# A change to a kernel

A Trainium2 kernel in raw Bass. Each change is traced through the code before it is run; then its result is given, and at the end why.

## The inputs

From the reference program:

~~~python
kernel_name = 'mk_perceiver_d1_seqx_r4_6a655e'
~~~

The reference program's inputs, by name, type and shape:

~~~text
x: float32 [32, 64, 256]
ctx_1024: float32 [32, 1601, 256]
L0_attn_Wr: float32 [256, 256]
L0_attn_Wk: float32 [256, 256]
L0_attn_Wv: float32 [256, 256]
L0_attn_Ww: float32 [256, 256]
L0_attn_Wo: float32 [256, 256]
L0_ffn_gate_w: float32 [8, 256]
L0_ffn_w1: float32 [8, 704, 256]
L0_ffn_w2: float32 [8, 256, 704]
L0_ffn_w3: float32 [8, 704, 256]
L0_ffn_sw1: float32 [704, 256]
L0_ffn_sw2: float32 [256, 704]
L0_ffn_sw3: float32 [704, 256]
~~~

## The kernel

This version passes the check below. Parts that the changes do not touch are left out, as marked.

~~~python
from contextlib import ExitStack
import numpy as np
import concourse.bass as bass
from concourse import mybir
F32 = mybir.dt.float32
F16 = mybir.dt.float16
BF16 = mybir.dt.bfloat16
I32 = mybir.dt.int32
U32 = mybir.dt.uint32
ALU = mybir.AluOpType
ACT = mybir.ActivationFunctionType
AX = mybir.AxisListType
P = 128
B, T, D = 32, 64, 256
N = 1601
KC = D // P
TILES = B * T // P
SEGS = 8
L = -(-N // SEGS)
GB = P // SEGS
GROUPS = B // GB
STEPS = T + SEGS - 1
SLOTS = STEPS + 1
W = L + 1
BIG = 5e22
QC = 2 * L
QUARTERS = SEGS // 2
HC = 2 * QC
UNITS = QUARTERS * TILES
GUNITS = UNITS // GROUPS
GTILES = TILES // GROUPS
LOADS = 2 * TILES
LATE_UNIT = GUNITS + 18
CT = -(-N // P)
CTH = -(-CT // 2)
# ... lines 36 to 39 left out
CH = 512
CHUNKS = B * T // CH
CTILES = CH // P
E, HID = 8, 704
HH = HID // 2
HC3 = -(-HH // P)
FULL = HH // P
CB = 4
# ... lines 48 to 55 left out
EPS_RMS = float(np.finfo(np.float32).eps)
MID = N + 1
LW = L + 1
DISTS = 4
TIE = 2.0 ** -36
# ... lines 61 to 63 left out
CODE_SLOTS = STEPS + 1
HALF_RSQRT_MAGIC = float(0x5F3759DF - 0x00800000)
QUADS = P // 32
SETS = GB // QUADS
LEFT = [(lane - SETS) % 32 for lane in range(32)]
RIGHT = [(lane + SETS) % 32 for lane in range(32)]
FIRST_LANE = [lane % SETS for lane in range(32)]
LOADED_WITH = {1: 0, 3: 2, 5: 4, 7: 6}
# ... lines 72 to 84 stand in the diff
    return ap.to_broadcast([n if k == at else s for k, s in enumerate(ap.shape)])
class Tally:
    def __init__(self):
        self.n = 0
    def __call__(self, by=1):
        self.n += by
        return self.n
def interleave(main, other, each):
    for n, _ in enumerate(main):
        for _ in range(each(n)):
            next(other, None)
    run(other)
# ... lines 97 to 116 left out
def chain(*parts):
    for part in parts:
        yield from part
# ... lines 120 to 131 left out
def code_width(q):
    return min(CB, STEPS - q * CB)
def scan_value(g, step):
    return g * STEP_INCS + 2 + 3 * step
def half_steps(q, h):
    return range(q * CB + 2 * h, min(STEPS, q * CB + 2 * h + 2))
def code_halves(n):
    q, at = n // CB - 1, n % CB
    if n == STEPS:
        return [(CODES - 1, 0), (CODES - 1, 1)]
    return [(q, at - 1)] if q >= 0 and at in (1, 2) and n < STEPS else []
def bar_halves(n):
    q, at = n // CB - 1, n % CB
    if n == STEPS:
        return [(CODES - 2, 1), (CODES - 1, 0), (CODES - 1, 1)]
# ... lines 147 to 152 stand in the diff
    return n % ROWS_RING if n < 2 * B // GROUPS else (n - 2 * B // GROUPS) % ROWS_RING2
def rows_before(n):
    return max((m for m in range(n) if rows_slot(m) == rows_slot(n)), default=None)
def rows_value(n):
    return sum(16 if m // 2 % 2 == 0 else 32 for m in range(n + 1) if rows_slot(m) == rows_slot(n))
# ... lines 158 to 183 left out
UNIT_OF = {unit: FIRST[n] + j for n, r in enumerate(RUNS) for j, unit in enumerate(r)}
def build(nc, x, ctx_nat, ctx_tr, wr_t, wk, wv_t, ww_t, wo_t, gate_t, w1_t, w3_t, w2_t, out):
    stack = ExitStack()
    with stack:
        sem = lambda name: stack.enter_context(nc.semaphore(name))
        psum = [stack.enter_context(nc.psum_tensor(f"bank{i}", [P, 512], F32)) for i in range(8)]
        latents2 = nc.dram_tensor("latents2", (B * T, D), F32).ap()
        kept_terms = nc.dram_tensor("kept_terms", (P, CT * P), F16).ap()
        spaced = nc.dram_tensor("spaced", (P, LANE), F32).ap()
        returned = nc.dram_tensor("returned", (2 * B * T + 2 + MOE_TILES * P, D), F32).ap()
        cursor = [nc.sbuf_base + (-nc.sbuf_base) % 32]
        def place(name, free, dt=F32):
            size = int(np.prod(free)) * mybir.dt.size(dt)
            at = cursor[0]
            cursor[0] += size + (-size) % 32
            assert cursor[0] <= nc.sbuf_usable_end, (name, cursor[0], nc.sbuf_usable_end)
            return nc.alloc_sbuf_tensor_at(name, [P] + list(free), dt, offset=at)
        def zone(size):
            at = cursor[0]
            cursor[0] += size + (-size) % 32
            return at
        ident = place("ident", [P])
        ones = place("ones", [P])
        before = place("before", [P])
        blocks = place("blocks", [P])
        row2 = place("row2", [LW], F16)
        lane_i = place("lane_i", [1], I32)
        seg_i = place("seg_i", [1], I32)
        seg, shift_rows, tiny = place("seg", [1]), place("shift_rows", [1]), place("tiny", [1])
# ... lines 213 to 215 left out
        inject = place("inject", [STEPS])
        after = cursor[0]
        cursor[0] = inject_at
        goal = place("goal", [MOE_TILES], U32)
        cursor[0] = after
        expert_io = place("expert_io", [GB])
        bb = place("bb", [TILES])
        threshold_at = cursor[0]
        threshold = [place(f"threshold{g}", [SLOTS]) for g in range(GROUPS)]
        after = cursor[0]
        cursor[0] = threshold_at
# ... lines 227 to 229 left out
        cursor[0] = after
        lane_b, pick, own = place("lane_b", [1], I32), place("pick", [SEGS]), place("own", [GB], F16)
# ... lines 232 to 239 left out
        after = cursor[0]
        cursor[0] = passed_at
        row1 = place("row1", [L])
        cursor[0] = after
        rms, rms2, rooting = place("rms", [CTILES]), place("rms2", [CTILES]), place("rooting", [1])
# ... lines 245 to 252 left out
        TABLE = SLOTS * W * 4
        PATH = ROWS_RING * CTH * D * 4 + 3 * CTH * P * 4 + GB * T * 2 + CT * P * 2
        HALF_TILES = 2 * (2 * HH + HC3 * P) * 4
        table_at = [zone(max(TABLE, PATH + HALF_TILES)), zone(TABLE)]
        work_at = cursor[0]
        W_UP, W_DN = 2 * KC * HID * 4, 2 * HC3 * D * 4
        end_at = nc.sbuf_usable_end // 32 * 32
        kept_at = end_at - (W_UP + W_DN + 2 * KC * CH * 4)
        def at(offset):
            cursor[0] = offset
        at(lat_at)
        latT = place("latT", [KC, B * T])
        table, code = [], []
        for g in range(GROUPS):
            at(table_at[g])
            table.append(place(f"table{g}", [SLOTS, W]))
            at(table_at[g])
            code.append(place(f"code{g}", [SLOTS, W], BF16))
        at(table_at[1])
        lat, latn = place("lat", [TILES, D]), [place(f"latn{i}", [CTILES, D]) for i in range(2)]
        more_ctxT = [place(f"ctxT{i}", [2, KC, HC]) for i in (2, 3)]
# ... lines 274 to 283 stand in the diff
        less, tie = place("less", [P]), place("tie", [P], BF16)
        align_end = work_at + 6 * CB * L * 4 - 2624
        assert cursor[0] <= align_end
        contexts_at = cursor[0]
        col_min.append(place("col_min2", [CB, L]))
        stays.append(place("stays2", [CB, LW], BF16))
        assert cursor[0] <= align_end
        at(contexts_at)
# ... lines 292 to 298 left out
        at(table_at[0])
        on_path = [place(f"on_path{i}", [CTH, P]) for i in range(3)]
        path_terms, row_terms = place("path_terms", [GB, T], F16), place("row_terms", [CT * P], F16)
# ... lines 302 to 357 left out
        tile_no, place_no, token_no = place("tile_no", [MOE_TILES], F16), place("place_no", [P], F16), place("token_no", [TILES], F16)
        tile_of_i, place_of_i = place("tile_of_i", [TILES, 2], I32), place("place_of_i", [TILES, 2], I32)
        tile_of, place_of = place("tile_of", [TILES, 2], F16), place("place_of", [TILES, 2], F16)
        at_place = [place(f"at_place{i}", [CTILES, P], F16) for i in range(4)]
        in_tile = [place(f"in_tile{i}", [CTILES, MOE_TILES], F16) for i in range(4)]
        assert cursor[0] <= kept_at
        early = (align_end - table_at[1]) // W_UP
        built, set_up = sem("built"), sem("set_up")
        lat_in = [sem(f"lat_in{c}") for c in range(CHUNKS)]
        ln, ln_root = sem("ln"), sem("ln_root")
        bb_done, lat_crossed, lat_turned = sem("bb_done"), sem("lat_crossed"), sem("lat_turned")
        ctx_in = [sem(f"ctx_in{i}") for i in range(4)]
        cleared, squared, ctx_read, product = sem("cleared"), sem("squared"), sem("ctx_read"), sem("product")
        z_dve, z_act, rooted, refined = sem("z_dve"), sem("z_act"), sem("rooted"), sem("refined")
        slope_dve, slope_act, left_over, dist_done = (sem(n) for n in ("slope_dve", "slope_act", "left_over", "dist_done"))
        dist_out = [sem(f"dist_out{i}") for i in range(DISTS)]
        filled, padded, third_clear = sem("filled"), sem("padded"), sem("third_clear")
        table_in = [sem(f"table_in{c}") for c in range(ROW_CHUNKS)]
# ... lines 376 to 381 stand in the diff
            sem(n) for n in ("weighed", "folded", "masked", "rows_read", "added"))
        rec_in, shared_in, up_in, dn_in = sem("rec_in"), sem("shared_in"), sem("up_in"), sem("dn_in")
        ks_found, ks_done = sem("ks_found"), sem("ks_done")
        h_crossed, h_turned, projected, gated, decayed, valued = (
            sem(n) for n in ("h_crossed", "h_turned", "projected", "gated", "decayed", "valued"))
        scaled, kv_done, scanned, mixed, mixed2 = (sem(n) for n in ("scaled", "kv_done", "scanned", "mixed", "mixed2"))
        rms_found, rms_in, rms_root, rms_done = sem("rms_found"), sem("rms_in"), sem("rms_root"), sem("rms_done")
        attended, x_added = sem("attended"), sem("x_added")
        latents2_out = sem("latents2_out")
        h2_crossed, h2_turned, gate_found, gate_own, gate_exp, exped = (
            sem(n) for n in ("h2_crossed", "h2_turned", "gate_found", "gate_own", "gate_exp", "exped"))
        slots_built, slots_own, counted, hot, placed, order_known = (
            sem(n) for n in ("slots_built", "slots_own", "counted", "hot", "placed", "order_known"))
        src_in = [sem(f"src_in{i}") for i in range(3)]
        src_crossed, src_turned = sem("src_crossed"), sem("src_turned")
        second_in = sem("second_in")
        upped, silued, hid_done, hid_crossed, hid_turned, downed, y_done = (
            sem(n) for n in ("upped", "silued", "hid_done", "hid_crossed", "hid_turned", "downed", "y_done"))
        y_out = [sem(f"y_out{i}") for i in range(2)]
        back_in = [sem(f"back_in{c}") for c in range(CHUNKS)]
# ... lines 402 to 408 stand in the diff
        counts, totals = psum[5][:, 0:TILES * E], psum[5][:, TILES * E:2 * TILES * E]
        places = [psum[5][:, 2 * TILES * E + k * MOE_TILES:2 * TILES * E + (k + 1) * MOE_TILES] for k in range(2)]
        def path_bank(part):
            return psum[2 + part]
        def code_rows(g, q, h):
            steps = half_steps(q, h)
            return code[g][:, steps[0]:steps[-1] + 1, 0:L]
        def shared_x(t, k):
            return h2T[t // CTILES % 2][:, k, t % CTILES * P:(t % CTILES + 1) * P]
        def gpsimd_program(e):
            heads = blocks[:, :].rearrange("p (h c) -> p h c", c=HD)
            iota = lambda tile_, pattern, first, step: e.iota(
                tile_, pattern, base=first, channel_multiplier=step, allow_small_or_imprecise_dtypes=True)
            e.memset(ident[:, :], 0.0).then_inc(built, 1)
            e.wait_ge(built, 1)
            e.affine_select(out=ident[:, :], in_=ident[:, :], compare_op=ALU.not_equal, fill=1.0, base=0,
                            pattern=[[-1, P]], channel_multiplier=1).then_inc(built, 1)
            e.iota(lane_i[:, :], [[0, 1]], base=0, channel_multiplier=1).then_inc(built, 1)
            iota(row1[:, :], [[1, L]], 1, 0).then_inc(built, 1)
            iota(inject[:, :], [[1, STEPS]], 0, 0).then_inc(built, 1)
            iota(expert_io[:, :], [[1, GB]], 0, 0).then_inc(built, 1)
            e.memset(blocks[:, :], 1.0).then_inc(built, 1)
            e.wait_ge(built, 7)
            e.affine_select(out=heads, in_=heads, compare_op=ALU.is_ge, fill=0.0, base=0,
                            pattern=[[-HD, P // HD], [0, HD]], channel_multiplier=1).then_inc(built, 1)
            e.wait_ge(built, 8)
            e.affine_select(out=heads, in_=heads, compare_op=ALU.is_ge, fill=0.0, base=HD - 1,
# ... lines 436 to 438 left out
            e.affine_select(out=before[:, :], in_=before[:, :], compare_op=ALU.is_gt, fill=0.0, base=0,
                            pattern=[[1, P]], channel_multiplier=-1).then_inc(built, 1)
            e.memset(ones[:, :], 1.0).then_inc(built, 1)
            e.memset(tiny[:, :], 1e-30).then_inc(built, 1)
            e.memset(magic[:, :], HALF_RSQRT_MAGIC).then_inc(built, 1)
# ... lines 444 to 449 stand in the diff
            e.memset(far[0:PADS, :], BIG).then_inc(filled, 1)
            for i in range(DISTS):
# ... lines 452 to 464 stand in the diff
            iota(tile_io[:, :], [[1, MOE_TILES]], 0, 0).then_inc(slots_built, 1)
            iota(tile_no[:, :], [[1, MOE_TILES]], 0, 0).then_inc(slots_built, 1)
            iota(place_no[:, :], [[1, P]], 0, 0).then_inc(slots_built, 1)
            iota(token_no[:, :], [[P, TILES]], 1, 1).then_inc(slots_built, 1)
            iota(spare_no[:, :], [[P, MOE_TILES]], 2 * B * T + 2, 1).then_inc(slots_built, 1)
            iota(half_io[:, :, :], [[1, 2 * MIXED]], 2 * PLAIN, 0).then_inc(slots_built, 1)
            iota(up_row[:, :], [[P, KC]], 0, 1).then_inc(slots_built, 1)
            iota(dn_row[:, :, :], [[HH, 2], [P, HC3]], 0, 1).then_inc(slots_built, 1)
            def load_source(k):
                e.indirect_dma_start(
                    out=src[k % 3][:, :], out_offset=None, in_=latents2[:, :],
                    in_offset=bass.IndirectOffsetOnAxis(ap=order[:, TILE_AT[k]:TILE_AT[k] + 1], axis=0)).then_inc(src_in[k % 3], 16)
            e.wait_ge(order_known, 5)
            e.wait_ge(latents2_out, 16 * CHUNKS)
# ... lines 479 to 488 left out
            def fetch(j, out, source, rows):
                e.indirect_dma_start(out=out, out_offset=None, in_=source.rearrange("e r n -> (e r) n"),
                                     in_offset=bass.IndirectOffsetOnAxis(ap=rows, axis=0)).then_inc(second_in, 16)
# ... lines 492 to 518 left out
        def vector_program(e):
            ln_n, gate_n, slot_n = Tally(), Tally(), Tally()
            e.wait_ge(built, BUILT)
            e.tensor_scalar(seg_i[:, :], lane_i[:, :], SETS.bit_length() - 1, SEGS - 1, ALU.logical_shift_right,
                            ALU.bitwise_and).then_inc(set_up, 1)
            e.wait_ge(set_up, 1)
            e.tensor_copy(seg[:, :], seg_i[:, :]).then_inc(set_up, 1)
            e.wait_ge(set_up, 2)
            e.tensor_scalar(start[:, :], seg[:, :], 0.0, BIG, ALU.is_gt, ALU.mult).then_inc(set_up, 1)
# ... lines 528 to 540 stand in the diff
                    e.bn_stats(stats[:, t + 1, :], from_[:, t + 1, :]).then_inc(ln, 1)
                    e.wait_ge(ln, ln_n())
                    e.bn_aggr(mv[:, t, :], stats[:, t, :]).then_inc(ln, 1)
                    e.wait_ge(ln, ln_n())
                    e.bn_aggr(mv[:, t + 1, :], stats[:, t + 1, :]).then_inc(ln, 1)
# ... lines 546 to 573 left out
            def latents(c):
                e.wait_ge(lat_in[c], 16)
                if c >= 2:
                    e.wait_ge(lat_turned, 2 * (c - 1))
                yield from layer_norm(c, lat[:, c * CTILES:(c + 1) * CTILES, :], latn[c % 2])
                yield
# ... lines 580 to 596 left out
            def distance_correct(u):
                i, nq = u % 2, unit_rows(u)
                zi, sl = z[i][:, 0:nq], slope[i][:, 0:nq]
                if u >= LATE_UNIT:
                    e.wait_ge(slope_act, u + 1 - GUNITS)
# ... lines 602 to 606 left out
                else:
                    e.wait_ge(slope_act, u + 1 - GUNITS)
# ... lines 609 to 618 left out
            def first_distances():
                distance_bias(0)
                yield
                for u in range(GUNITS):
                    distance_left(u)
                    if u:
                        distance_add(u - 1)
                    distance_slope(u)
                    if u + 1 < GUNITS:
                        distance_bias(u + 1)
                    distance_correct(u)
                    yield
                distance_add(u)
# ... lines 632 to 648 left out
            def code_stays(g, q):
# ... lines 650 to 653 left out
                e.tensor_tensor(stays[i][:, 0:n, 0:L], tb[:, k0:k0 + n, 0:L], tb[:, k0:k0 + n, 1:W],
                                ALU.is_gt).then_inc(stayed, 1)
            def code_final(g, q):
# ... lines 657 to 659 left out
                rows = code[g][:, k0:k0 + n, 0:LW]
                e.tensor_tensor(rows, stays[i][:, 0:n, :], rows, ALU.subtract).then_inc(coded, 1)
            def align(g):
                tb, places_ = table[g], MINIMA[g]
                if g:
                    e.wait_ge(product, UNITS)
                    e.wait_ge(squared, UNITS)
                    e.memset(stays[2][:, :, L:LW], 0.0).then_inc(third_clear, 1)
# ... lines 668 to 674 stand in the diff
                    if step:
                        e.wait_ge(step_done, scan_value(g, step - 1))
                        e.stream_shuffle(cur[:, 0:1], prev[:, L:W], LEFT).then_inc(step_done, 1)
                    if at == 0 and q >= places_:
                        e.wait_ge(gapped, half_count(g, q - places_, 1))
                    e.tensor_tensor(low, prev[:, 1:W], prev[:, 0:L], ALU.min).then_inc(step_done, 1)
                    if at == 0 and q >= 1:
                        code_stays(g, q - 1)
                    if at == 1 and q >= places_:
                        code_final(g, q - places_)
                    first = start[:, 0:1] if step == 0 else cur[:, 0:1]
                    e.wait_ge(step_done, scan_value(g, step) - 1)
                    e.tensor_tensor_scan(cur[:, 1:W], low, cur[:, 1:W], first, ALU.min, ALU.add).then_inc(step_done, 1)
# ... lines 688 to 695 left out
                e.memset(th[:, STEPS:SLOTS], 2.0 * N + 1).then_inc(back_done, 1)
                done()
                for step in range(STEPS - 1, -1, -1):
                    old, new = th[:, step + 1:step + 2], th[:, step:step + 1]
                    e.wait_ge(back_done, done.n)
                    e.stream_shuffle(beyond[:, L:LW], old, RIGHT).then_inc(back_done, 1)
# ... lines 702 to 706 left out
                    e.tensor_tensor_reduce(passed[:, :], beyond[:, :], code[g][:, step, 0:LW], 1.0, -60000.0, ALU.add,
                                           ALU.max, new).then_inc(back_done, 1)
                    done()
                    if step >= T:
                        e.wait_ge(back_done, done.n)
                        e.tensor_tensor(new, new, inject[:, step:step + 1], ALU.max).then_inc(back_done, 1)
                        done()
                    yield
                assert done.n == BACK_INCS * (g + 1)
                e.wait_ge(back_done, done.n)
                path_features(g)
            def row_features():
                n = Tally()
                e.tensor_scalar(lane_b[:, :], lane_i[:, :], SETS - 1, QUADS.bit_length() - 1, ALU.bitwise_and,
                                ALU.logical_shift_left).then_inc(shaped, 1)
# ... lines 722 to 728 stand in the diff
                e.scalar_tensor_tensor(pick_c[:, :], pick[:, 4:5], -64.0, pick[:, 5:6], ALU.mult, ALU.subtract).then_inc(shaped, 1)
# ... lines 730 to 757 stand in the diff
                lim, lohi, low, sums = (beyond[:, 0:T + 1], beyond[:, T + 1:2 * T + 1], beyond[:, 2 * T + 1:3 * T + 1],
                                        passed[:, 0:T])
                e.stream_shuffle(lim, threshold[g][:, 0:T + 1], FIRST_LANE).then_inc(termed, 1)
                e.wait_ge(termed, n())
                e.tensor_scalar(lim, lim, 1.0, -1.0 - MID, ALU.max, ALU.add).then_inc(termed, 1)
                e.wait_ge(termed, n())
                e.tensor_tensor(lohi, beyond[:, 0:T], beyond[:, 1:T + 1], ALU.mult).then_inc(termed, 1)
                e.tensor_scalar(sums, beyond[:, 0:T], pick[:, 0:1], pick_c[:, 0:1], ALU.mult, ALU.add).then_inc(termed, 1)
                e.wait_ge(termed, n(2))
                e.tensor_scalar(high[:, :], lohi, 1.0 / 64, None, ALU.mult).then_inc(termed, 1)
                e.scalar_tensor_tensor(sums, beyond[:, 1:T + 1], pick[:, 1:2], sums, ALU.mult, ALU.add).then_inc(termed, 1)
                e.wait_ge(termed, n(2))
                e.scalar_tensor_tensor(low, high[:, :], -64.0, lohi, ALU.mult, ALU.add).then_inc(termed, 1)
                e.scalar_tensor_tensor(sums, high[:, :], pick[:, 2:3], sums, ALU.mult, ALU.subtract).then_inc(termed, 1)
                e.wait_ge(termed, n(2))
                e.scalar_tensor_tensor(feature[:, :], low, pick[:, 3:4], sums, ALU.mult, ALU.add).then_inc(termed, 1)
# ... lines 774 to 779 left out
            def add_rows(pairs):
                for pair in pairs:
# ... lines 782 to 786 left out
                    e.tensor_tensor(xr[:, pair, :], xr[:, pair, :], psum[pair % 2][:, 0:D], ALU.add).then_inc(added, 1)
                    yield
            def recurrence(c):
# ... lines 790 to 800 left out
                for oc in range(KC):
# ... lines 802 to 804 left out
                    e.memset(decay[:, 0:CH:T], 0.0).then_inc(scaled, 1)
# ... lines 806 to 816 left out
                e.tensor_scalar(rms[:, :], psum[4][:, 0:CTILES], 1.0 / D, EPS_RMS, ALU.mult, ALU.add).then_inc(rms_in, 1)
# ... lines 818 to 906 left out
            def last_recurrence():
                c, t0 = CHUNKS - 1, TILES - CTILES
                first = [2 * UNIT_OF["shared", t] for t in range(8, 12)]
# ... lines 910 to 958 left out
            def tile_experts():
# ... lines 960 to 974 left out
                e.tensor_scalar(tile_expert[:, 0:PLAIN], tile_io[:, 0:PLAIN], float(E - 1), None, ALU.min).then_inc(slots_own, 1)
# ... lines 976 to 982 left out
            def slots():
                flat = lambda tile_: tile_[:, :, :].rearrange("p t e -> p (t e)")
                e.wait_ge(back_done, BACK_INCS * GROUPS)
# ... lines 986 to 988 left out
                e.wait_ge(gate_own, GATE_OWN * CHUNKS)
# ... lines 990 to 998 left out
                e.tensor_scalar(upto_half[:, :], incl[:, :, TILES - 1], float(HALF - 1), None, ALU.add).then_inc(slots_own, 1)
# ... lines 1000 to 1012 left out
                e.tensor_scalar(own_end[:, :], parts_f[:, 0, :], float(P), None, ALU.mult).then_inc(slots_own, 1)
# ... lines 1014 to 1016 left out
                e.tensor_tensor(is_single[:, :, :], base[:, :, :], bc(own_end[:, :], TILES, 1), ALU.is_ge).then_inc(slots_own, 1)
# ... lines 1018 to 1028 left out
                e.tensor_tensor(is_single[:, :, :], is_single[:, :, :], bc(further[:, :], TILES, 1), ALU.mult).then_inc(slots_own, 1)
# ... lines 1030 to 1048 left out
                e.wait_ge(latents2_out, 16 * CHUNKS)
# ... lines 1050 to 1064 left out
                e.wait_ge(placed, 2 * CHUNKS)
# ... lines 1066 to 1078 left out
            def add_shares():
                for n, t in enumerate(SHARES):
                    e.wait_ge(back_in[t // CTILES], 16)
                    e.wait_ge(y_done, UNIT_OF["shared", t if t in (12, 13) else 11] + 1)
                    for k in range(2):
                        e.scalar_tensor_tensor(xr[:, t, :], back[:, t, k, :], weight[:, t, k:k + 1], xr[:, t, :], ALU.mult,
                                               ALU.add).then_inc(shared_added, 1)
                        if k == 0:
# ... lines 1087 to 1093 stand in the diff
                       behind_second)
            run(add_rows(range(8, 12)))
            run(together(recurrence(2), add_rows(range(12, 16))))
            last_recurrence()
            run(experts(RUNS[3]))
            interleave(experts(RUNS[4]), add_shares(), lambda n: 0 if n < 2 else 2 if n < 6 else 3)
        def scalar_program(e):
            def latents(c):
                for _ in range(2):
                    yield
                e.wait_ge(ln, LN_INCS * c + 2 * CTILES + 1)
                e.activation(ln_a[:, :], ln_b[:, :], ACT.Sqrt).then_inc(ln_root, 1)
# ... lines 1106 to 1112 stand in the diff
                    t = c * CTILES + 2 * h
# ... lines 1114 to 1119 stand in the diff
                nq, i = unit_rows(u), u % 2
                e.wait_ge(ctx_in[ctx_slot(n)], ctx_value(n))
                if u >= 2:
                    e.wait_ge(product, u - 1)
                e.activation(sq[i][:, :, :, 0:nq], ctxT[ctx_slot(n)][:, :, :, q * QC:q * QC + nq],
                             ACT.Square).then_inc(squared, 1)
            def distance_roots(u):
                pair, i, nq = u // QUARTERS, u % 2, unit_rows(u)
                zi, ri = z[i][:, 0:nq], root[i][:, 0:nq]
                if u < GUNITS:
                    e.wait_ge(z_dve, u + 1)
                else:
                    e.wait_ge(product, u + 1)
                    e.wait_ge(dist_done, u - 1)
                    e.activation(zi, psum[u % 3][:, 0:nq], ACT.Relu, bias=bb[:, pair:pair + 1]).then_inc(z_act, 1)
                    e.wait_ge(z_act, u - GUNITS + 1)
                e.activation(ri, zi, ACT.Sqrt, bias=tiny[:, 0:1]).then_inc(rooted, 1)
                e.wait_ge(rooted, 2 * u + 1)
                e.activation(root2[i][:, 0:nq], ri, ACT.Square).then_inc(rooted, 1)
                if u >= GUNITS:
                    e.wait_ge(rooted, 2 * u + 2)
                    e.activation(slope[i][:, 0:nq].bitcast(I32), root2[i][:, 0:nq].bitcast(I32), ACT.Identity,
                                 bias=magic[:, 0:1], scale=-0.5).then_inc(slope_act, 1)
# ... lines 1143 to 1153 left out
            def code_bar(g, q, h):
                n = len(half_steps(q, h))
                e.wait_ge(gapped, half_count(g, q, h))
                e.activation(code_rows(g, q, h), psum[6 + h][:, 0:n * L].rearrange("p (s c) -> p s c", c=L), ACT.Relu,
                             bias=unpassed[:, 0:1], scale=-2 * PASSED / TIE).then_inc(barred, 1)
                if h:
                    k0, n = q * CB, code_width(q)
                    e.activation(code[g][:, k0:k0 + n, L:LW], bc(last[:, :], n, 1), ACT.Copy).then_inc(edged, 1)
# ... lines 1162 to 1168 left out
            def path_mask(n):
# ... lines 1170 to 1177 left out
                e.activation(m[:, 0:4 + left // P, :], m[:, 0:4 + left // P, :], ACT.Relu, bias=ones[:, 0:1],
                             scale=-1.0).then_inc(masked, 1)
# ... lines 1180 to 1190 left out
            def key_weights():
                for k in range(KC):
                    e.wait_ge(ks_found, k + 1)
                    e.activation(w_ks[:, k, :], psum[4 + k][:, 0:D], ACT.Copy).then_inc(ks_done, 1)
            def norm_root(n):
# ... lines 1196 to 1198 left out
                e.activation(ln_a[:, :], ln_b[:, :], ACT.Sqrt).then_inc(ln_root, 1)
                for _ in range(4):
                    yield
            def recurrence(c):
# ... lines 1203 to 1206 left out
                for h in range(2):
                    e.wait_ge(h_crossed, 2 * c + h + 1)
                    e.activation(hT[:, :, 2 * h * P:(2 * h + 2) * P], psum[4 + h][:, :].rearrange("p (k n) -> p k n", k=KC),
                                 ACT.Copy).then_inc(h_turned, 1)
                yield
                for oc in range(KC):
# ... lines 1213 to 1220 left out
                    e.activation(decay[:, :], decay[:, :], ACT.Copy, scale=0.99).then_inc(scaled, 1)
                    yield
                    e.wait_ge(projected, 4 * n + 3)
                    e.activation(val[:, oc, :], psum[4][:, :], ACT.Copy).then_inc(valued, 1)
                    yield
                    e.wait_ge(mixed, n + 1)
                    e.activation(mix2[:, oc, :], mix[:, oc, :], ACT.Square).then_inc(mixed2, 1)
                    yield
                e.wait_ge(rms_in, c + 1)
                e.activation(rms2[:, :], rms[:, :], ACT.Sqrt).then_inc(rms_root, 1)
# ... lines 1231 to 1234 left out
                for h in range(2):
# ... lines 1236 to 1238 left out
                    e.activation(h2T[c % 2][:, :, 2 * h * P:(2 * h + 2) * P],
                                 psum[5 - h][:, :].rearrange("p (k n) -> p k n", k=KC), ACT.Copy).then_inc(h2_turned, 1)
# ... lines 1241 to 1248 left out
            def turn_source(t):
# ... lines 1250 to 1252 left out
                e.activation(srcT[t % 2][:, :, :], psum[5][:, 0:D].rearrange("p (k n) -> p k n", k=KC),
                             ACT.Copy).then_inc(src_turned, 1)
# ... lines 1255 to 1260 left out
            def turn_hidden(h):
# ... lines 1262 to 1265 left out
                e.activation(hidT[i][:, :, :], psum[6][:, 0:HC3 * P].rearrange("p (c n) -> p c n", c=HC3),
                             ACT.Copy).then_inc(hid_turned, 1)
# ... lines 1268 to 1282 left out
            def last_recurrence():
                c, n0 = CHUNKS - 1, KC * (CHUNKS - 1)
                first = [2 * UNIT_OF["shared", t] for t in range(8, 12)]
# ... lines 1286 to 1288 left out
                for h in range(2):
                    e.wait_ge(h_crossed, 2 * c + h + 1)
                    e.activation(hT[:, :, 2 * h * P:(2 * h + 2) * P], psum[4 + h][:, :].rearrange("p (k n) -> p k n", k=KC),
                                 ACT.Copy).then_inc(h_turned, 1)
# ... lines 1293 to 1299 left out
                def rest(oc):
# ... lines 1301 to 1305 left out
                    e.activation(decay[:, :], decay[:, :], ACT.Copy, scale=0.99).then_inc(scaled, 1)
                    e.wait_ge(projected, 4 * n + 3)
                    e.activation(val[:, oc, :], psum[6][:, :], ACT.Copy).then_inc(valued, 1)
                def square(oc):
                    e.wait_ge(mixed, n0 + oc + 1)
                    e.activation(mix2[:, oc, :], mix[:, oc, :], ACT.Square).then_inc(mixed2, 1)
# ... lines 1312 to 1319 left out
                e.activation(rms2[:, :], rms[:, :], ACT.Sqrt).then_inc(rms_root, 1)
                run(norm_root(CHUNKS + 2 * c + 1))
                for h in range(2):
                    silu_hidden(first[1] + h)
                for h in range(2):
                    e.wait_ge(upped, 4 * UNIT_OF["shared", 7] + 4)
                    e.wait_ge(h2_crossed, 2 * c + h + 1)
                    e.activation(h2T[c % 2][:, :, 2 * h * P:(2 * h + 2) * P],
                                 psum[5 - h][:, :].rearrange("p (k n) -> p k n", k=KC), ACT.Copy).then_inc(h2_turned, 1)
                for h in range(2):
                    turn_hidden(first[1] + h)
                e.activation(rooting[:, :], tiny[:, :], ACT.Exp)
                e.wait_ge(gate_own, GATE_OWN * c + 3)
                e.activation(sc[:, :, :], lg[:, :, :], ACT.Exp).then_inc(exped, 1)
                for unit in range(2, 4):
                    for h in range(2):
                        silu_hidden(first[unit] + h)
# ... lines 1337 to 1342 stand in the diff
            interleave(align(1), chain(add_rows(range(0, 4)), together(recurrence(0), add_rows(range(4, 8))),
                                       beside(recurrence(1), experts(RUNS[0] + RUNS[1]), shared_beside)),
                       behind_second)
            run(add_rows(range(8, 12)))
            run(together(recurrence(2), add_rows(range(12, 16))))
# ... lines 1348 to 1350 left out
        def tensor_program(e):
            def latents(c):
                e.wait_ge(ln, LN_INCS * (c + 1))
                for h in range(2):
                    if c:
                        e.wait_ge(lat_turned, 2 * c + h - 1)
                    for k in range(KC):
                        for j in range(2):
                            last = e.transpose(psum[6 + h][:, (2 * k + j) * P:(2 * k + j + 1) * P],
                                               latn[c % 2][:, 2 * h + j, k * P:(k + 1) * P], ident[:, :])
                    last.then_inc(lat_crossed, 1)
            def distance_products(u):
# ... lines 1363 to 1368 left out
                elif u >= GUNITS + 3:
                    e.wait_ge(z_act, u - 2 - GUNITS)
# ... lines 1371 to 1374 left out
                last.then_inc(ctx_read, 1)
                e.wait_ge(squared, u + 1)
# ... lines 1377 to 1381 left out
            def code_gap(g, q, h):
# ... lines 1383 to 1385 left out
                if q == 0 and h == 0:
                    e.wait_ge(lat_turned, 2 * CHUNKS)
# ... lines 1388 to 1393 left out
                e.matmul(gap, tie[:, :], stays[i][:, 2 * h:2 * h + n, 0:L], start=False, stop=True).then_inc(gapped, 1)
# ... lines 1395 to 1401 left out
            def distance_left(u):
# ... lines 1403 to 1407 left out
                e.matmul(psum[3 + i][:, 0:nq], less[:, :], root2[i][:, 0:nq], start=False, stop=True).then_inc(left_over, 1)
# ... lines 1409 to 1666 left out
            def last_recurrence():
                c, t0, n0 = CHUNKS - 1, TILES - CTILES, KC * (CHUNKS - 1)
                first = [2 * UNIT_OF["shared", t] for t in range(8, 12)]
# ... lines 1670 to 1725 left out
                e.wait_ge(ln, LN_INCS * (CHUNKS + 2 * c + 2))
                e.wait_ge(x_added, TILES)
# ... lines 1728 to 1772 left out
        def sync_program(e):
            def load_ctxT(n):
                i, pair, half = ctx_slot(n), n // 2, n % 2
                c0, c1 = half * HC, min(N, (half + 1) * HC)
                for b in range(2):
                    e.dma_start(ctxT[i][:, b, :, 0:c1 - c0],
                                ctx_tr[pair_of(pair)[b]].rearrange("(k p) i -> p k i", p=P)[:, :, c0:c1]).then_inc(ctx_in[i], 16)
            def following(n):
                later = [m for m in range(n + 1, LOADS) if ctx_slot(m) == ctx_slot(n)]
                return later[:1]
            def load_rows(n):
# ... lines 1784 to 1786 left out
                i, r0, r1 = rows_slot(n), half * CTH * P, min(N, (half + 1) * CTH * P)
# ... lines 1788 to 1793 left out
                if r0 + full * P < r1:
                    e.dma_start(rows_c[i][0:r1 - r0 - full * P, full, :],
                                ctx_nat[2 * pair + b][r0 + full * P:r1, :]).then_inc(rows_in[i], 16)
# ... lines 1797 to 1799 left out
            def load_dn(tile_, n, signal):
                for half in range(2):
                    r0 = half * HH
                    e.dma_start(tile_[:, half * HC3:half * HC3 + FULL, :],
                                w2_t[n, r0:r0 + FULL * P, :].rearrange("(k p) n -> p k n", p=P)).then_inc(signal, 16)
                    e.dma_start(tile_[0:HH - FULL * P, half * HC3 + FULL, :],
                                w2_t[n, r0 + FULL * P:r0 + HH, :]).then_inc(signal, 16)
            def store_latents2(c):
                t0 = c * CTILES
                e.wait_ge(ln, LN_INCS * (CHUNKS + 2 * c + 2))
                e.dma_start(latents2.rearrange("(n p) d -> p n d", p=P)[:, t0:t0 + CTILES, :],
                            hn[:, :, :]).then_inc(latents2_out, 16)
            def overlapping(ap):
                return bass.AP(ap.tensor, ap.offset, [list(ap.ap[0]), [L, 2], [1, W]])
            def store_distance(u):
                pair, q = divmod(u, QUARTERS)
                i = u % DISTS
# ... lines 1817 to 1823 stand in the diff
                                overlapping(dist[i][b * T:(b + 1) * T, :])).then_inc(dist_out[i], 16)
            def load_table(pair):
                g = pair // GTILES
                first = LOADED_WITH[pair % GTILES]
                sets = range(2 * first // QUADS, (2 * pair % GB + 2) // QUADS)
                e.wait_ge(cleared, g + 1)
# ... lines 1830 to 1854 stand in the diff
                if u == QUARTERS:
                    store_pads()
                if u % GUNITS:
                    store_distance(u - 1)
                    pair, g = u // QUARTERS - 1, u // GUNITS
                    if u % QUARTERS == 1 and pair % GTILES in LOADED_WITH and pair // GTILES == g:
                        run(loading)
# ... lines 1862 to 1874 stand in the diff
            e.wait_ge(terms_kept, 16)
            e.dma_start(first_terms[:, :], kept_terms[:, :]).then_inc(terms_in, 16)
            for n in range(3):
                load_rows(n)
            e.wait_ge(dist_done, UNITS)
# ... lines 1880 to 1887 left out
            e.dma_start(row_terms[:, :], kept_terms[:, :]).then_inc(terms_in, 16)
# ... lines 1889 to 1908 left out
            e.wait_ge(coded, GROUPS * CODES)
# ... lines 1910 to 1913 left out
            e.wait_ge(rows_read, 2 * TILES)
            e.wait_ge(masked, 2 * TILES)
            for n in range(E):
                load_dn(w_dn[:, n], n, dn_in)
            e.wait_ge(back_done, BACK_INCS * GROUPS)
# ... lines 1919 to 1921 left out
            e.wait_ge(latents2_out, 16 * CHUNKS)
            e.wait_ge(gate_own, GATE_OWN * CHUNKS)
# ... lines 1924 to 1962 left out
~~~

## The check

Each version is built for the chip and then run in the instruction-level simulator with its race detector on. The run must end, and the outputs must be finite and agree with the reference within bounds. A version can fail by a data race, a semaphore race, a deadlock, NaN or inf, wrong values, a read of memory that it has not written, or a refusal by the build. The simulator fills memory that was never written with NaN and refuses most reads of bytes that still belong to an earlier tile. The race detector takes semaphore waits and drains, with what follows from them, as order. Queue order serves between TensorE's matmuls and transposes, except in the row-tile case below; on another engine it does not order a compute instruction's write after an earlier compute instruction's read, whatever the distance. It also counts as data races, when nothing orders them, two engines on one PSUM bank and 32-partition quadrant, reads included; two matmuls from different row tiles of one tiling mode into one bank and quadrant; and two Pool instructions in which different Q7 cores both read or both write the same 16 partitions, the cores being counted from each operand's start partition. A wait on an engine's compute instruction covers its earlier compute instructions. Most reads of SBUF or PSUM bytes last written under another tensor's name are refused, padding included.

## Change 1, to the kernel above

~~~diff
--- before.py
+++ after.py
@@ -72,13 +72,15 @@
 PADS = GB * (SEGS - 1)
 FEW_ROWS = 8
 ROW_CHUNKS = -(-STEPS // FEW_ROWS)
+EARLY_CHUNKS = 2
+MADE_ROW = 1 + EARLY_CHUNKS * FEW_ROWS
 LANE = STEPS * W
 PAD = SEGS * W
 LN_INCS = 2 * CTILES + 1 + 6 + CTILES
 STEP_INCS = 2 + 3 * (STEPS - 1)
 GATE_OWN = 6 + 2 * CTILES + 1 + 2 + 3
 LATENTS_AT = {6: 1, 13: 2, 20: 3}
-SHAPED = 14
+SHAPED = 12
 BACK_INCS = 1 + 3 * STEPS + (STEPS - T)
 def bc(ap, n, at):
     ap = ap.unsqueeze(at)
@@ -147,6 +149,9 @@
     return [(q, at - 2)] if q >= 0 and at in (2, 3) and n < STEPS else []
 def half_count(g, q, h):
     return g * HALVES + 2 * q + h + 1
+def table_in_value(g, c):
+    first = SETS if c < EARLY_CHUNKS else 1
+    return 16 * (first + g * SETS)
 def dist_slot_value(u):
     return 32 * (u // DISTS + 1)
 def rows_slot(n):
@@ -274,10 +279,11 @@
         assert cursor[0] <= table_at[1] + TABLE
         far = place("far", [PAD])
         assert cursor[0] <= table_at[1] + TABLE
-        at(table_at[1])
+        at(table_at[0] + MADE_ROW * W * 4)
         made_terms = place("made_terms", [CT * P], F16)
         made_low, made_high = place("made_low", [CT * P]), place("made_high", [CT * P], F16)
-        assert cursor[0] <= table_at[1] + TILES * D * 4
+        made_sq = place("made_sq", [CT * P])
+        assert cursor[0] <= table_at[0] + TABLE
         at(work_at)
         col_min = [place(f"col_min{i}", [CB, L]) for i in range(2)]
         stays = [place(f"stays{i}", [CB, LW], BF16) for i in range(2)]
@@ -376,6 +382,7 @@
         step_done, stayed, gapped, barred, edged, coded, back_done, termed, spread = (
             sem(n) for n in ("step_done", "stayed", "gapped", "barred", "edged", "coded", "back_done", "termed", "spread"))
         numbered, shaped, terms_kept, terms_in = sem("numbered"), sem("shaped"), sem("terms_kept"), sem("terms_in")
+        numbers_squared = sem("numbers_squared")
         x_in = sem("x_in")
         rows_in = [sem(f"rows_in{i}") for i in range(ROWS_RING2)]
         weighed, folded, masked, rows_read, added = (
@@ -402,7 +409,6 @@
         shared_added, result = sem("shared_added"), sem("result")
         BUILT = 17
         SET_UP = 11
-        TABLE_IN = [16 * SETS * (g + 1) for g in range(GROUPS)]
         PADDED = 16
         x_tiles = x.rearrange("b t d -> (b t) d").rearrange("(n p) d -> p n d", p=P)
         out_tiles = out.rearrange("b t d -> (b t) d").rearrange("(n p) d -> p n d", p=P)
@@ -444,6 +450,7 @@
             e.memset(unpassed[:, :], -PASSED).then_inc(built, 1)
             for i in range(2):
                 e.memset(stays[i][:, :, L:LW], 0.0).then_inc(built, 1)
+            iota(made_low[:, :], [[2, CT * P]], 2 - MID, 0).then_inc(numbered, 1)
             def clear_table(g):
                 tb = table[g]
                 e.memset(tb[:, 0:1, :], BIG).then_inc(cleared, 1)
@@ -452,13 +459,10 @@
                 e.memset(dist[i][:, 0:1], BIG).then_inc(filled, 1)
             e.memset(dist[QUARTERS - 1][:, 1 + N - (QUARTERS - 1) * QC:1 + QC], BIG).then_inc(filled, 1)
             clear_table(0)
-            e.wait_ge(bb_done, TILES)
-            iota(made_low[:, :], [[2, CT * P]], 2 - MID, 0).then_inc(numbered, 1)
             e.wait_ge(lat_turned, 2 * CHUNKS)
             e.wait_ge(bb_done, TILES)
             e.wait_ge(product, GUNITS)
             e.wait_ge(dist_done, GUNITS)
-            e.wait_ge(terms_kept, 16)
             e.wait_ge(padded, PADDED)
             clear_table(1)
             e.wait_ge(gate_own, GATE_OWN * CHUNKS)
@@ -528,13 +532,14 @@
             e.tensor_scalar(shift_rows[:, :], seg[:, :], float(L), None, ALU.mult).then_inc(set_up, 1)
             e.tensor_scalar(inject[:, :], inject[:, :], seg[:, 0:1], None, ALU.subtract).then_inc(set_up, 1)
             e.tensor_scalar(last[:, :], seg[:, :], float(SEGS - 1), 4 * PASSED, ALU.is_ge, ALU.mult).then_inc(set_up, 1)
-            e.wait_ge(set_up, 6)
-            e.tensor_scalar(row2[:, 0:L], row1[:, :], shift_rows[:, 0:1], 2.0, ALU.add, ALU.mult).then_inc(set_up, 1)
-            e.tensor_scalar(inject[:, :], inject[:, :], float(T), 2.0 * N + 1, ALU.is_ge, ALU.mult).then_inc(set_up, 1)
-            e.memset(row2[:, L:LW], 0.0).then_inc(set_up, 1)
-            e.tensor_scalar(less[:, :], ident[:, :], -1.0, None, ALU.mult).then_inc(set_up, 1)
-            e.tensor_scalar(tie[:, :], ident[:, :], -TIE, None, ALU.mult).then_inc(set_up, 1)
-            e.wait_ge(set_up, SET_UP)
+            def more_set_up():
+                e.wait_ge(set_up, 6)
+                e.tensor_scalar(row2[:, 0:L], row1[:, :], shift_rows[:, 0:1], 2.0, ALU.add, ALU.mult).then_inc(set_up, 1)
+                e.tensor_scalar(inject[:, :], inject[:, :], float(T), 2.0 * N + 1, ALU.is_ge, ALU.mult).then_inc(set_up, 1)
+                e.memset(row2[:, L:LW], 0.0).then_inc(set_up, 1)
+                e.tensor_scalar(less[:, :], ident[:, :], -1.0, None, ALU.mult).then_inc(set_up, 1)
+                e.tensor_scalar(tie[:, :], ident[:, :], -TIE, None, ALU.mult).then_inc(set_up, 1)
+                e.wait_ge(set_up, SET_UP)
             def layer_norm(n, from_, to):
                 for t in range(0, CTILES, 2):
                     e.bn_stats(stats[:, t, :], from_[:, t, :]).then_inc(ln, 1)
@@ -668,7 +673,7 @@
                     e.wait_ge(third_clear, 1)
                 for step in range(STEPS):
                     if step % FEW_ROWS == 0:
-                        e.wait_ge(table_in[step // FEW_ROWS], TABLE_IN[g])
+                        e.wait_ge(table_in[step // FEW_ROWS], table_in_value(g, step // FEW_ROWS))
                     prev, cur = tb[:, step, :], tb[:, step + 1, :]
                     q, at = divmod(step, CB)
                     low = col_min[minima_slot(g, q)][:, at, :]
@@ -722,7 +727,6 @@
                 e.tensor_single_scalar(seg_i[:, :], lane_i[:, :], 5, ALU.logical_shift_right).then_inc(shaped, 1)
                 e.tensor_scalar(pick[:, :], expert_io[:, 0:SEGS], seg[:, 0:1], None, ALU.is_equal).then_inc(shaped, 1)
                 e.wait_ge(shaped, n(3))
-                yield
                 e.tensor_tensor(own_b[:, :], lane_b[:, :], seg_i[:, :], ALU.add).then_inc(shaped, 1)
                 e.tensor_tensor(pick_x[:, :], pick[:, 0:1], pick[:, 1:2], ALU.add).then_inc(shaped, 1)
                 e.scalar_tensor_tensor(pick_k[:, :], pick[:, 2:3], 64.0, pick[:, 3:4], ALU.mult, ALU.add).then_inc(shaped, 1)
@@ -730,28 +734,19 @@
                 e.wait_ge(shaped, n(4))
                 e.tensor_scalar(own[:, :], expert_io[:, :], own_b[:, 0:1], None, ALU.is_equal).then_inc(shaped, 1)
                 n()
-                yield
                 e.wait_ge(numbered, 1)
                 e.tensor_scalar(made_terms[:, :], made_low[:, :], pick_x[:, 0:1], pick_k[:, 0:1], ALU.mult,
                                 ALU.add).then_inc(shaped, 1)
-                yield
-                e.tensor_tensor(made_low[:, :], made_low[:, :], made_low[:, :], ALU.mult).then_inc(shaped, 1)
-                e.wait_ge(shaped, n(2))
-                yield
-                e.tensor_scalar(made_high[:, :], made_low[:, :], 1.0 / 64, None, ALU.mult).then_inc(shaped, 1)
+                e.wait_ge(numbers_squared, 2)
+                e.scalar_tensor_tensor(made_sq[:, :], made_high[:, :], -64.0, made_sq[:, :], ALU.mult,
+                                       ALU.add).then_inc(shaped, 1)
                 e.wait_ge(shaped, n())
-                yield
-                e.scalar_tensor_tensor(made_low[:, :], made_high[:, :], -64.0, made_low[:, :], ALU.mult,
-                                       ALU.add).then_inc(shaped, 1)
-                yield
                 e.scalar_tensor_tensor(made_terms[:, :], made_high[:, :], pick[:, 4:5], made_terms[:, :], ALU.mult,
                                        ALU.add).then_inc(shaped, 1)
                 e.wait_ge(shaped, n(2))
-                yield
-                e.scalar_tensor_tensor(made_terms[:, :], made_low[:, :], pick[:, 5:6], made_terms[:, :], ALU.mult,
+                e.scalar_tensor_tensor(made_terms[:, :], made_sq[:, :], pick[:, 5:6], made_terms[:, :], ALU.mult,
                                        ALU.add).then_inc(shaped, 1)
                 assert n() == SHAPED
-                yield
             def path_features(g):
                 n = Tally()
                 n(9 * g)
@@ -1087,7 +1082,9 @@
                             e.wait_ge(shared_added, 2 * n + 1)
                     yield
             run(latents(0))
-            interleave(first_distances(), chain(latents(1), latents(2), latents(3), row_features()), lambda n: 1)
+            more_set_up()
+            row_features()
+            interleave(first_distances(), chain(latents(1), latents(2), latents(3)), lambda n: 1)
             interleave(second_distances(), align(0), lambda n: 1)
             interleave(align(1), chain(add_rows(range(0, 4)), pause(), together(recurrence(0), add_rows(range(4, 8))),
                                        beside(recurrence(1), chain(pause(), experts(RUNS[0] + RUNS[1])), shared_beside)),
@@ -1106,7 +1103,7 @@
                 for _ in range(4):
                     yield
                 e.wait_ge(ln, LN_INCS * (c + 1))
-                for t in range(c * CTILES, (c + 1) * CTILES):
+                for t in range(c * CTILES, c * CTILES + 2):
                     e.activation(lat[:, t, :], latn[c % 2][:, t % CTILES, :], ACT.Square,
                                  accum_out=bb[:, t:t + 1]).then_inc(bb_done, 1)
                 for h in range(2):
@@ -1114,6 +1111,9 @@
                     e.wait_ge(lat_crossed, 2 * c + h + 1)
                     e.activation(latT[:, :, t * P:(t + 2) * P], psum[6 + h][:, :].rearrange("p (k n) -> p k n", k=KC),
                                  ACT.Copy, scale=-2.0).then_inc(lat_turned, 1)
+                for t in range(c * CTILES + 2, (c + 1) * CTILES):
+                    e.activation(lat[:, t, :], latn[c % 2][:, t % CTILES, :], ACT.Square,
+                                 accum_out=bb[:, t:t + 1]).then_inc(bb_done, 1)
                 yield
             def squares(u):
                 n, q = divmod(u, 2)
@@ -1337,6 +1337,11 @@
                     for h in range(2):
                         turn_hidden(first[unit] + h)
             e.wait_ge(built, BUILT)
+            e.activation(rooting[:, :], tiny[:, :], ACT.Sqrt)
+            e.wait_ge(numbered, 1)
+            e.activation(made_sq[:, :], made_low[:, :], ACT.Square).then_inc(numbers_squared, 1)
+            e.wait_ge(numbers_squared, 1)
+            e.activation(made_high[:, :], made_sq[:, :], ACT.Copy, scale=1.0 / 64).then_inc(numbers_squared, 1)
             run(latents(0))
             interleave(distances(0), chain(latents(1), latents(2), latents(3)), lambda n: 1)
             interleave(distances(1), align(0), lambda n: CB // 2)
@@ -1817,7 +1822,7 @@
                 e.wait_ge(dist_done, u + 1)
                 if u == GUNITS:
                     for c in range(ROW_CHUNKS):
-                        e.wait_ge(table_in[c], TABLE_IN[0])
+                        e.wait_ge(table_in[c], table_in_value(0, c))
                 for b in range(2):
                     at_lane = pair_of(pair)[b] % GB * SEGS * LANE + 2 * q * (LANE + W)
                     e.dma_start(bass.AP(spaced.tensor, at_lane, [[W, T], [LANE + W, 2], [1, W]]),
@@ -1830,25 +1835,41 @@
                 e.wait_ge(padded, PADDED)
                 for i in range(DISTS):
                     e.wait_ge(dist_out[i], dist_slot_value(QUARTERS * pair + i))
-                for c in range(ROW_CHUNKS):
+                for c in range(ROW_CHUNKS if g else EARLY_CHUNKS):
                     r0, r1 = c * FEW_ROWS, min(STEPS, (c + 1) * FEW_ROWS)
                     for i in sets:
                         e.dma_start(table[g][i:P:SETS, 1 + r0:1 + r1, :].rearrange("p r c -> p (r c)"),
                                     spaced[32 * i:32 * (i + 1), r0 * W:r1 * W]).then_inc(table_in[c], 16)
                     yield
-            for c in range(CHUNKS):
+            def load_lanes(c):
+                r0, r1 = c * FEW_ROWS, min(STEPS, (c + 1) * FEW_ROWS)
+                lanes = bass.AP(spaced.tensor, r0 * W, [[LANE, P // SETS], [P // SETS * LANE, SETS], [1, (r1 - r0) * W]])
+                e.dma_start(table[0][:, 1 + r0:1 + r1, :].rearrange("p r c -> p (r c)"), lanes).then_inc(table_in[c], 16)
+            def load_latents(c):
                 e.dma_start(lat[:, c * CTILES:(c + 1) * CTILES, :],
                             x_tiles[:, c * CTILES:(c + 1) * CTILES, :]).then_inc(lat_in[c], 16)
-            for n in range(4):
-                load_ctxT(n)
+            load_latents(0)
+            load_ctxT(0)
+            load_latents(1)
+            load_ctxT(1)
+            load_latents(2)
+            load_latents(3)
+            load_ctxT(2)
+            load_ctxT(3)
             def store_pads():
                 e.wait_ge(filled, 1)
                 e.dma_start(bass.AP(spaced.tensor, T * W, [[SEGS * LANE, GB], [LANE + W, SEGS - 1], [1, PAD]]),
                             far[0:PADS, :]).then_inc(padded, 16)
+            AFTER = (LOADS // GROUPS - 4, LOADS // GROUPS - 3)
+            def load_second(n):
+                for m in following(n):
+                    e.wait_ge(ctx_read, 2 * n + 2)
+                    e.wait_ge(squared, 2 * n + 2)
+                    load_ctxT(m)
             loading = iter(())
             for u in range(UNITS):
                 if u % 2:
-                    for m in following(u // 2):
+                    for m in following(u // 2) if u // 2 not in AFTER else []:
                         e.wait_ge(ctx_read, u + 1)
                         e.wait_ge(squared, u + 1)
                         load_ctxT(m)
@@ -1862,13 +1883,21 @@
                         loading = load_table(pair)
                     for _ in range(2):
                         next(loading, None)
+                if u == QUARTERS + 2:
+                    e.wait_ge(shaped, SHAPED)
+                    e.dma_start(kept_terms[:, :], made_terms[:, :]).then_inc(terms_kept, 16)
+                if u == GUNITS - 3:
+                    load_second(AFTER[0])
                 if u % GUNITS == GUNITS - 1:
                     store_distance(u)
                     run(loading)
                     run(load_table(u // QUARTERS))
                 if u == GUNITS - 1:
-                    e.wait_ge(shaped, SHAPED)
-                    e.dma_start(kept_terms[:, :], made_terms[:, :]).then_inc(terms_kept, 16)
+                    e.wait_ge(terms_kept, 16)
+                    for c in range(EARLY_CHUNKS, ROW_CHUNKS):
+                        load_lanes(c)
+                        if c == EARLY_CHUNKS + 1:
+                            load_second(AFTER[1])
             e.wait_ge(product, UNITS)
             e.dma_start(xr[:, :, :], x_tiles).then_inc(x_in, 16)
             e.wait_ge(coded, CODES)
~~~

### Trace

1. The hunks in order.
- Constants: `EARLY_CHUNKS = 2`, `MADE_ROW = 17`, `SHAPED` 14 to 12.
- `table_in_value(g, c)` replaces `TABLE_IN`.
- `made_terms`, `made_low` and `made_high` move from `table_at[1]` into table 0 from row 17. `made_sq` is new.
- New semaphore `numbers_squared`.
- GpSimd: the `made_low` iota moves early. Its first `bb_done` wait and its `terms_kept` wait go.
- Vector: half of the set-up becomes `more_set_up()`, after `latents(0)`. `row_features` loses its yields and the in-place squaring.
- ScalarE: two tiles of `bb` squares now follow the turns. It also gets a Sqrt into `rooting` and makes `made_sq` and `made_high`.
- Sync: per-chunk table waits, `load_lanes`, reordered first loads, `load_second`, and an earlier `kept_terms` store.

2. Space and overlap. A table row is 202*4 = 808 bytes. `MADE_ROW` starts at 17*808 = 13736. The four tensors take 3328+6656+3328+6656 = 19968 and end at 33704, under TABLE = 58176. The offset is a multiple of 8, so fp32 and fp16 both start on their element size, as the Trainium skill's SBUF page asks. Early chunks 0 and 1 write rows 1 to 16, ending at byte 13736, and `clear_table(0)` writes only row 0. Neither touches the made tensors.

3. `shaped` counts. `lane_b`, `seg_i` and `pick` make 3. `own_b`, `pick_x`, `pick_k` and `pick_c` make 7, and `own` makes 8. The first `made_terms` is 9 and `made_sq` is 10. `e.wait_ge(shaped, n())` waits for 9. Is that one short? The next instruction reads `made_high` (ScalarE's), `pick`, and `made_terms` (number 9), so 9 is enough. It is number 11; `n(2)` waits for 11, which covers `made_sq` at 10. The last is 12, so the assertion holds. Every yield in the function is removed, so the plain call `row_features()` really executes.

4. Made values across engines. The iota increments `numbered`; ScalarE waits for it and writes `made_sq`. It waits `numbers_squared` 1 and writes `made_high`. Vector waits `numbered` 1 before reading `made_low`, and `numbers_squared` 2 before rewriting `made_sq`. All reads follow completed writes under the same names. Values run from -1600 to 1726; the largest square is 2979076, below 2^24. Divided by 64 it is about 46548, finite in fp16. The remainder is at most 1024 and a multiple of 4, so it is exact whichever way `made_high` rounded. `made_terms` gets the same three contributions as before.

5. Set-up order. Six `set_up` increments stand before; `more_set_up` waits 6 and adds 5, giving 11. Could another engine waiting for `SET_UP` block `latents(0)`? Vector's `latents(0)` needs `lat_in[0]` and ScalarE's root. Apart from its self-wait on `numbers_squared`, ScalarE's new prefix waits only `built` and `numbered`, both GpSimd increments made before it waits on anything later. There is no cycle. `seg_i` is rewritten after its read at `set_up` 2 was waited for. `tiny` is covered by `built`; the new `rooting` write precedes the Exp one on the same engine, with self-waits such as `e.wait_ge(rooted, 2 * u + 1)` between.

6. Moved squares. Vector `latents(c)` with c = 2 waits `lat_turned` 2, then reuses `latn[0]`. Formerly both turns came after all four squares, so that wait covered the reads. Now tiles 2 and 3 are squared after the second turn, so `lat_turned` 2 no longer covers them. Is there another order? ScalarE makes chunk 2's `ln_root` only in its `latents(2)`, after all of `latents(0)`. It waits `LN_INCS * c + 2 * CTILES + 1`, that is after statistics and one further Vector step; 6+4 increments remain, the last four being the normalised writes that need the root. The exact line waiting on `ln_root` is left out, but the normalised value depends on it. Given that, a wait on a ScalarE instruction covers its earlier squares, and the `latn[0]` write is ordered. The same holds for chunk 3 and `latn[1]`.

7. `bb_done` still rises in tile order. GpSimd keeps `e.wait_ge(bb_done, TILES)` before `clear_table(1)`, and table 1 loads wait `cleared` 2, so overwriting `lat` remains ordered after the squares. Removing the `terms_kept` wait is matched by the made tensors leaving table 1.

8. `table_in` values. Pairs 1, 3, 5 and 7 load sets {0}, {1}, {2}, {3}. For group 0 chunks 0 and 1 that is 4 DMAs, 64; chunks 2 to 8 get one `load_lanes`, 16. Group 1 adds 64 everywhere, giving 128 and 80. `table_in_value` gives 64, 16, 128, 80. Sync waits for the group 0 values at `store_distance(32)`, before reusing `spaced` and before any group 1 increment.

9. `load_lanes` addressing. The old load puts `spaced` row 32*i+j at partition i+4*j. The new source has dims j (32, step LANE), i (4, step 32*LANE), and a run. Flat row 4*j+i reads row j+32*i, the same map. Partition 5 (j=1, i=1) reads row 33 in both. The SBUF side is 128 partitions in dim 0. Is 32x4xn against 128xn acceptable? `store_pads` already pairs 16x7xPAD with 112xPAD. The last chunk has rows 64 to 70, within LANE.

10. Ordering of `load_lanes`. It follows `run(load_table(7))`, which waits `padded` and every `dist_out[i]` at 32*8 = 256, so all 32 group 0 stores have landed. It also follows `terms_kept` 16. That store waited for `shaped` 12, which includes Vector's reads and, transitively, ScalarE's and GpSimd's. The overwrite of the made tensors is ordered. The store at u = 6 waits only for early Vector work.

11. Context loads. `AFTER` = (12, 13). The odd-u branch skips u = 25 and 27; `load_second(12)` runs at u = 29, and `load_second(13)` at u = 31 after chunk 3. Each is issued once. Its `ctx_read` and `squared` waits are 26 and 28, already reachable. Could it deadlock? The load after 13 now follows `store_distance(31)`, needing `dist_done` 32. If `ctx_slot` gives 17, it serves units 34 and 35. TensorE or ScalarE would need to request unit 34 before finishing 31, a lookahead of three. `sq` has two buffers and products use `psum[u % 3]`, which suggests two at most: units 32 and 33, served by the load issued at u = 29. The ordering lines of `distances` and of `ctx_slot` are left out, so this is not fully closed.

12. First loads reordered. They fill separate slots with separate semaphores `lat_in[c]` and `ctx_in[i]`; the order does not alter any value.

13. Weighing. No printed line yields a fault. The riskiest new access is the rewrite of `latn[c % 2]` against the late squares, closed by the `ln_root` dependence in step 6. The overwrite of the made tensors is closed by `e.wait_ge(terms_kept, 16)`. The remaining risk is the delayed context load with unprinted lookahead. The forecast is a pass.

Verdict before the run: it passes the check (chance of passing: 80 in 100).

### Result

The version was refused by the build.

~~~text
AssertionError: SBUF tensor made_terms_116 offset=55048 not aligned to 32
  line 1990, in kernel: build(nc, *aps, result)
  line 283, in build: made_terms = place("made_terms", [CT * P], F16)
  line 205, in place: return nc.alloc_sbuf_tensor_at(name, [P] + list(free), dt, offset=at)
~~~

## Trying a fix

The build refuses `made_terms` because its byte offset 55048 is not a multiple of 32. The change sets the cursor with `at(table_at[0] + MADE_ROW * W * 4)`. A row is 202 * 4 = 808 bytes, so 17 rows give 13736, which leaves 8 modulo 32. The base is 55048 - 13736 = 41312, an exact multiple. `at` stores its argument unrounded, and `place` rounds only the step to the next tensor, so `made_low`, `made_high` and `made_sq` would be misaligned too. Step 2 checked element size, not the allocator's 32-byte rule. A repair that rounds the start must round it upward: rounding down would enter row 16, which early chunk 1 loads. Rounding at this line keeps `MADE_ROW` and the early chunks. The other printed starts are rounded zones or existing offsets.

~~~diff
--- before.py
+++ after.py
@@ -280,5 +280,5 @@
         far = place("far", [PAD])
         assert cursor[0] <= table_at[1] + TABLE
-        at(table_at[0] + MADE_ROW * W * 4)
+        at(table_at[0] + MADE_ROW * W * 4 + (-MADE_ROW * W * 4) % 32)
         made_terms = place("made_terms", [CT * P], F16)
         made_low, made_high = place("made_low", [CT * P]), place("made_high", [CT * P], F16)
~~~

The start moves by 24 bytes to 55072, a multiple of 32. The four sizes are also multiples of 32, so all four tensors align. They end 33728 bytes into table 0, under 58176, and stay above the rows of chunks 0 and 1. No count changes. The build stopped before any simulation, so a race on the late squares or a deadlock over the delayed context load could still show; the printed waits make a pass likelier. Chance of passing: 80 in 100.

The patched version passed the check.

The build accepts the patched version and the simulator run passes, so no second fault showed; it was not run on a chip. The patch cures the fault for the check by moving the four tensors up 24 bytes, within table 0. It gives up no overlap and no part of the change, adds no wait, and needs no other printed place mended. The one hunk was tested alone.

## Why change 1 failed

The rule is the allocator's: `alloc_sbuf_tensor_at`, as `place` calls it here, takes only offsets that are multiples of 32. `place` rounds the size it adds to the cursor, so every tensor placed after an `at` keeps the remainder modulo 32 of the offset given there.

The old `at(table_at[1])` used a zone start. Those are aligned, because the cursor starts rounded and `zone` adds rounded sizes.

On a chip. The build refuses this version, so no program exists and nothing reaches a chip.

The trace in hindsight. Step 2 went wrong. It wrote "The offset is a multiple of 8, so fp32 and fp16 both start on their element size, as the Trainium skill's SBUF page asks." That is true of an operand's start, but it was assumed to be the only alignment rule, and the allocator has a stricter one.

The printed code points to it. `cursor = [nc.sbuf_base + (-nc.sbuf_base) % 32]`, the `(-size) % 32` in both `place` and `zone`, and `end_at = nc.sbuf_usable_end // 32 * 32` all round to 32. The changed `at` is fed a row count times the row size with no rounding.

Step 13's "No printed line yields a fault" falls with it. The counts in steps 3, 8 and 10 recount correctly. Step 6 rests on a left-out `ln_root` wait, and step 11 left the context load partly open; the patched version keeps the changed lines of both as the change wrote them and passes.

To carry over. When a change places an SBUF tensor at a hand-computed offset, reduce that offset modulo the alignment the allocator requires, 32 bytes as this kernel calls it; alignment to the element size is not enough to get through the build.
